# AdaLN block: Mamba mixer, then layers of windowed attention and feed-forward

A Trainium2 kernel in raw Bass, and a series of changes to it. Each change is traced through the code, then its result is given.

The kernel runs one queue each for DMA, tensor, scalar, vector and pool work, and counting semaphores alone order them across engines. After a Mamba phase over four batches come two layers of attention; body number `I` is `l * NB + b`. Each body makes 17 passes that project queries, keys and values, rotate the queries and keys and normalise those of chunk 0, then 19 passes over 16 groups of window scores, while the feed-forward of the preceding body `J` is interleaved. One PSUM tensor of eight banks is shared by all steps, and SBUF views are carved from one arena, with `hs` lying inside the feed-forward buffer `gbuf`. Several semaphores start above zero, for example `qk_ok` at 1, and `halves_ok` at 2 so that the first waits on a free slot pass.

## The inputs

The reference program's inputs, by name, type and shape:

~~~text
L0_attn_x: float32 [4, 1024, 128]
L0_attn_ln_w: float32 [128]
L0_attn_ln_b: float32 [128]
L0_attn_W_in: float32 [128, 512]
L0_attn_conv_w: float32 [256, 1, 4]
L0_attn_conv_b: float32 [256]
L0_attn_W_xproj: float32 [256, 136]
L0_attn_W_dt: float32 [8, 256]
L0_attn_b_dt: float32 [256]
L0_attn_A_log: float32 [256, 64]
L0_attn_D: float32 [256]
L0_attn_W_out: float32 [256, 128]
L0_ffn_wqkv: float32 [2, 128, 1536]
L0_ffn_q_scale: float32 [2, 64]
L0_ffn_k_scale: float32 [2, 64]
L0_ffn_wo: float32 [2, 512, 128]
L0_ffn_ln_g: float32 [2, 128]
L0_ffn_ln_b: float32 [2, 128]
L0_ffn_w1: float32 [2, 128, 682]
L0_ffn_b1: float32 [2, 682]
L0_ffn_w2: float32 [2, 341, 128]
L0_ffn_b2: float32 [2, 128]
L0_c: float32 [4, 128]
L0_wmod: float32 [128, 768]
~~~

## The kernel

This version passes the check below. Parts that the changes do not touch are left out, as marked.

~~~python
from contextlib import ExitStack
import numpy as np
import concourse.bass as bass
from concourse import mybir
F32 = mybir.dt.float32
BF16 = mybir.dt.bfloat16
ALU = mybir.AluOpType
ACT = mybir.ActivationFunctionType
AX = mybir.AxisListType.X
P = 128
NB = 4
L = 1024
BANK = 512
NC2 = L // BANK
D = 128
HALVES = 2
DI = HALVES * P
NS = 64
TAPS = 4
RANK = D // 16
GRP = 32
NG = 2 * NS // GRP
LAYERS = 2
HEADS = 8
DH = 64
WIN = 64
NW = L // WIN
PAIRS = HEADS // 2
INNER = HEADS * DH
HID = int(D * 4 * 2 / 3)
FB = 3
FROWS = [min(P, HID - P * f) for f in range(FB)]
TOK = L // P
BLOCKS = 2 * PAIRS
STEPS = NC2 * BLOCKS
QUAD = 4
GROUPS = PAIRS * NW // QUAD
CQ = NW // NC2
TILES = BANK // P
LAG = 3
EPS = 1e-5
GELU = "gelu_and_others"
EXP = "exp_and_others"
LOG = "natural_log"
LN2 = float(np.log(2.0))
NORM_SHIFT = 20
LN_SLACK = 2e-7
class Steps:
    def __init__(self, eng, sem):
        self.eng, self.sem, self.base, self.k, self.outer = eng, sem, 0, 0, []
    def done(self, inst):
        inst.then_inc(self.sem, 1)
        self.k += 1
    def wait(self):
        self.eng.wait_ge(self.sem, self.base + self.k)
    def enter(self, var, per):
        self.outer.append((self.base, self.k, per))
        self.base, self.k = self.base + self.k + var * per, 0
    def leave(self, times):
        base, k, per = self.outer.pop()
        assert self.k == per, (self.k, per)
        self.base, self.k = base, k + per * times
def inv_bank(f):
    return 5 if f >= BLOCKS else 6 + f % 2
LN_AT = {3: ("dev", 0), 5: ("var", 0), 7: ("norm", 0), 8: ("dev", 1), 10: ("var", 1), 12: ("norm", 1)}
FFN_AT = {1: ("ag", 0, 0), 2: ("ag", 0, 1), 3: ("ag", 0, 2), 7: ("w2", 0, 0),
          8: ("ag", 1, 0), 9: ("ag", 1, 1), 10: ("ag", 1, 2), 16: ("w2", 1, 0)}
GELU_AT = {4: 0, 12: 1}
WO_AT = 11
NORM_AT = (8, 10, 11)
INV_AT = (13, 14, 15, 16)
FINAL_AT = {3: (0,), 4: (1, 2), 5: (3,), 6: (4,), 7: (5,), 8: (6,), 9: (7,)}
VECS = {"ln_w": 1, "ln_b": 1, "c": NB, "conv_b": HALVES, "b_dt": HALVES, "D": HALVES, "qk": 4 * LAYERS,
        "ln_g": LAYERS, "ln_b2": LAYERS, "b2": LAYERS, "b1": 2 * FB * LAYERS}
def adaln_block(nc, x, vecs, W_in, conv_w, W_xproj, W_dt, A_log, W_out, wqkv, wo, w1, w2, wmod,
                k_ident, k_centre, k_heads, k_spread, k_select, k_mask, k_tables, out):
    with ExitStack() as ctx:
        def sb(name, shape, dt=F32):
            return ctx.enter_context(nc.sbuf_tensor(name, shape, dt))
        def sem(name):
            return ctx.enter_context(nc.semaphore(name))
        ps = ctx.enter_context(nc.psum_tensor("ps", [P, 8, BANK], F32))
        def banks(first, n=NC2, rows=slice(0, P)):
            return ps[rows, first:first + n, :].rearrange("p a b -> p (a b)")
# ... lines 85 to 106 left out
        ARENA = 44100
        arena = sb("arena", [P, ARENA])
        used = [0]
        def carve(n):
            a = arena[:, used[0]:used[0] + n]
            used[0] += n
            assert used[0] <= ARENA, used[0]
            return a
        def carve3(a, n):
            return carve(a * n).rearrange("p (a n) -> p a n", a=a)
# ... lines 117 to 133 left out
        A = carve3(HALVES, NS)
# ... lines 135 to 141 left out
        BC_BANKS = (4, 6, 2, 0)
        def left(g, rows):
            return hC[g // 2][rows, g % 2, :]
        used[0] = 0
        w_qkv = carve(3 * INNER)
        w_rot = carve(2 * INNER)
        w_o = carve3(PAIRS, D)
        w_1 = carve(2 * HID)
        w_2 = carve3(FB, D)
        heads = carve3(BLOCKS, 3 * GRP)
        unhead = carve(BLOCKS * P // 2).bitcast(BF16).rearrange("p (a n) -> p a n", a=BLOCKS)
        mask = carve(BANK).bitcast(BF16).rearrange("p (a n) -> p a n", a=2)
        tables = carve3(4, L)
        gbuf = carve(FB * BANK)
        hs = gbuf[:, 0:L]
        abuf = carve(PAIRS * BANK)
        qraw = [t.rearrange("p (a n) -> p a n", a=PAIRS) for t in (abuf, carve(PAIRS * BANK))]
        qbd = carve(PAIRS * NW * P).rearrange("p (a w n) -> p a w n", a=PAIRS, w=NW)
        kT = carve(PAIRS * (L + WIN)).rearrange("p (a n) -> p a n", a=PAIRS)
        vtok = carve3(NW, INNER)
        oT = carve3(PAIRS, BANK)
        qcos = carve3(2, BANK)
# ... lines 164 to 170 left out
        nparts = carve(BANK // 2).bitcast(BF16)
        smax = carve3(2, QUAD)
        ssum = carve3(2, QUAD)
        srec = carve3(2, QUAD)
        xend = qbd.rearrange("p a w n -> p (a w n)")[:, 0:NB * L].rearrange("p (b n) -> p b n", b=NB)
        fs = lnA
        fdev, fsq = lnB[:, 0:BANK], lnB[:, BANK:]
        fin = lnC[:]
        x1_dram = nc.dram_tensor("x1_parked", (P, NB, L), F32, kind="Internal").ap()
        names = """consts_in mod_in mamba_in select_in silu_c mod_ps mod_sb consts_ok prep_ok a_ok
            x_in ln_dev ln_sq ln_var_ps ln_eps ln_rstd ln_bc ln_kept hres_ok xn_ok xc_ps z_ps u_ok zs_ok
            dtr_ps dtr_ok bc_ps bc_hi bc_r1 bc_mid bc_ok dt_ps sp_abs sp_x sp_y sp_ok du_ok
            b_ps dbu_ok c_ps c_ok da_ok h_ok hc_ok y_acc gated mix_ps x1_ok batch_ok
            ident16_ok attn_in wo_in ffn_in weights_ok hs_ok v_ps v_ok v_moved0 v_moved1 qk_ps sq_ok ss_ps halves_ok raw_ok
            norm_log norm_exp norm_min norm_hi norm_rest norm_mid norm_ok inv_ps qk_ok
            sim_ps max_ok shifted exp_ok sum_ok rsum_ok prob_ok pt_ps pt_ok o_ps o_ok wo_ps attn_ok fs_ok
            f_dev f_sq f_kept f_var f_eps f_rstd f_bc f_norm f_in ag_ps av_ok g_ok gelu_ok ff_ok w2_ps f_out
            parked x1_back end_ok stored
            vec_step act_step pool_step marks""".split()
        s = {n: sem(n) for n in names}
# ... lines 191 to 198 left out
        def attn_loads(l):
            return [(w_qkv, wqkv[l]), (tables, k_tables)]
        def ffn_loads(l):
            full = (FB - 1) * P
            return [(w_1, w1[l]),
                    (w_2[:, 0:FB - 1, :], w2[l, 0:full].rearrange("(a p) n -> p a n", p=P)),
                    (w_2[0:FROWS[-1], FB - 1, :], w2[l, full:HID])]
        N_ATTN, N_FFN = len(attn_loads(0)), len(ffn_loads(0))
        def passed(eng):
            eng.sem_inc(s["marks"], 1)
        def table(act, name):
            passed(act)
            act.preload_act_table_set(name)
        block = ctx.enter_context(nc.Block())
        N_LN_MAMBA = 3
        N_FIRST = 2
        @block.sync
        def _(sp):
            for dst, src in mod_loads:
                sp.dma_start(dst, src).then_inc(s["mod_in"], 16)
            for b in range(NB):
                sp.dma_start(xT[:, b, :], x[:, b, :]).then_inc(s["x_in"], 16)
            for dst, src in mamba_loads:
                sp.dma_start(dst, src).then_inc(s["mamba_in"], 16)
            for b in range(NB):
                sp.wait_ge(s["x1_ok"], NC2 * (b + 1))
                sp.dma_start(x1_dram[:, b, :], xT[:, b, :]).then_inc(s["parked"], 16)
            sp.wait_ge(s["batch_ok"], NC2 * NB + 1)
            sp.wait_ge(s["parked"], 16 * NB)
            for dst, src in phase_loads:
                sp.dma_start(dst, src).then_inc(s["consts_in"], 16)
            def move_values(I):
                for half in range(2):
                    sp.wait_ge(s["v_ok"], TOK * I + (half + 1) * TOK // 2 + 2)
                    w, end = half * CQ, (half + 1) * CQ
                    skip = 2 * (w == 0)
                    sp.dma_start(vtok[0:WIN, w + skip:end:2, :], vtok[WIN:P, w + skip - 1:end - 1:2, :])\
                        .then_inc(s[f"v_moved{half}"], 16)
                    sp.dma_start(vtok[WIN:P, w:end:2, :], vtok[0:WIN, w + 1:end:2, :]).then_inc(s[f"v_moved{half}"], 16)
            for l in range(LAYERS):
                if l:
                    sp.wait_ge(s["ss_ps"], STEPS * NB * l + 2)
                    sp.wait_ge(s["halves_ok"], STEPS * NB * l + 2)
                    sp.wait_ge(s["v_ps"], TOK * NB * l)
                for dst, src in attn_loads(l):
                    sp.dma_start(dst, src).then_inc(s["attn_in"], 16)
                if l:
                    sp.wait_ge(s["wo_ps"], NC2 * NB * l)
                sp.dma_start(w_o, wo[l].rearrange("(a p) n -> p a n", p=P)).then_inc(s["wo_in"], 16)
                move_values(l * NB)
                if l:
                    sp.wait_ge(s["w2_ps"], NC2 * NB * l)
                for dst, src in ffn_loads(l):
                    sp.dma_start(dst, src).then_inc(s["ffn_in"], 16)
                for b in range(1, NB):
                    move_values(l * NB + b)
            sp.wait_ge(s["attn_ok"], NC2 * LAYERS * NB)
            sp.dma_start(xend, x1_dram).then_inc(s["x1_back"], 16)
            for b in range(NB):
                sp.wait_ge(s["end_ok"], b + 1)
                sp.dma_start(out[:, b, :], xend[:, b, :]).then_inc(s["stored"], 16)
            sp.wait_ge(s["stored"], 16 * NB)
        @block.tensor
        def _(pe):
            def variances(bank, squares, t0):
                for t in range(TILES):
                    mm = pe.matmul(ps[:, bank, t:t + 1], squares[:, t0 + t * P:t0 + (t + 1) * P], mean_col[:],
                                   start=True, stop=True)
                return mm
            def on_all_rows(bank, ch):
                for t in range(TILES):
                    mm = pe.matmul(ps[:, bank, t * P:(t + 1) * P], rstd[:, ch, t:t + 1].broadcast_to([P, P]),
                                   ident[:], start=True, stop=True)
                return mm
            def deviations(src, ready, n):
                for ch in range(NC2):
                    pe.wait_ge(s[ready], n + (ch if ready != "x_in" else 0))
                    pe.matmul(ps[:, 4 + ch, :], centre[:], src(ch), start=True, stop=True)\
                        .then_inc(s["ln_dev"], 1)
            def ln_variances(q):
                for ch in range(NC2):
                    pe.wait_ge(s["ln_sq"], NC2 * q + ch + 1)
                    variances(6 + ch, lnB, ch * BANK).then_inc(s["ln_var_ps"], 1)
            def ln_roots(q):
                for ch in range(NC2):
                    pe.wait_ge(s["ln_rstd"], NC2 * q + ch + 1)
                    on_all_rows(6 + ch, ch).then_inc(s["ln_bc"], 1)
            def chunk(ap, ch):
                return ap[:, ch * BANK:(ch + 1) * BANK]
# ... lines 288 to 311 left out
                def z_proj(m):
                    for ch in range(NC2):
                        o = ch * BANK + TAPS - 1
                        mm = pe.matmul(ps[:, 4 + 2 * m + ch, :], w_in[:, DI + m * P:DI + (m + 1) * P],
                                       xn[:, o:o + BANK], start=True, stop=True)
                    mm.then_inc(s["z_ps"], 1)
# ... lines 318 to 333 left out
                def dt_proj(m, first):
                    for ch in range(NC2):
                        mm = pe.matmul(ps[:, first + ch, :], w_dt[0:RANK, m * P:(m + 1) * P],
                                       chunk(dtr, ch), start=True, stop=True)
                    mm.then_inc(s["dt_ps"], 1)
# ... lines 339 to 354 left out
            def states(b, q, norms):
# ... lines 356 to 361 left out
                def spread_b(n, par, G):
                    pe.wait_ge(s["dbu_ok"], G + 1)
                    for ch in range(NC2):
                        mm = pe.matmul(ps[:, 4 + ch, :], select[0:3 * GRP, n, :],
                                       bcs[0:3 * GRP, par, ch * BANK:(ch + 1) * BANK], start=True, stop=True)
                    mm.then_inc(s["b_ps"], 1)
# ... lines 368 to 383 left out
                with pe.Fori(1, GRP - 1) as i:
                    G = b * NS + 2 * i + 1
# ... lines 386 to 393 left out
                G = b * NS + NS - 1
                spread_c(GRP - 1, 1, G)
                halves = [(k, m) for k in range(LAG + 1) for m in range(HALVES)]
                def last_sums(first, end):
                    for k, m in halves[first:end]:
                        sum_half((NS - 1 - LAG + k) % 2, G - LAG + k, m)
# ... lines 400 to 438 left out
            def project(I, st):
                ch, j = st // BLOCKS, st % BLOCKS
                col = (j % 2) * INNER + (j // 2) * P
                pe.wait_ge(s["halves_ok"], STEPS * I + st + 1)
                pe.matmul(ps[:, st % 2, :], w_qkv[:, col:col + P], chunk(hs, ch), start=True, stop=True)
                pe.matmul(ps[:, 2 + st % 2, :], w_rot[:, col:col + P], chunk(hs, ch),
                          start=True, stop=True).then_inc(s["qk_ps"], 1)
            def values(I, t):
                pe.wait_ge(s["v_ok"], TOK * I + t + 1)
                pe.matmul(ps[:, 6 + t % 2, :], hs[:, t * P:(t + 1) * P], w_qkv[:, 2 * INNER:],
                          start=True, stop=True).then_inc(s["v_ps"], 1)
            def norms(I, st):
                ch, j = st // BLOCKS, st % BLOCKS
                if j == 0 and ch:
                    pe.wait_ge(s["norm_log"], NC2 * I + ch)
                pe.wait_ge(s["sq_ok"], STEPS * I + st + 3)
                pe.matmul(ps[0:3 * GRP, 4, :], heads[:, j, :], qsq[:, st % 2, :],
                          start=(j == 0), stop=(j == BLOCKS - 1)).then_inc(s["ss_ps"], 1)
            def inverse(I, f):
                ch, j = f // BLOCKS, f % BLOCKS
                pe.wait_ge(s["norm_ok"], NC2 * I + ch + 1)
                if ch:
                    pe.wait_ge(s["qk_ok"], STEPS * I + f + 1)
                elif j > 1:
                    pe.wait_ge(s["qk_ok"], STEPS * I + f)
                else:
                    pe.wait_ge(s["v_ok"], TOK * (I + 1) + 2)
                pe.matmul(ps[:, inv_bank(f), :], unhead[0:3 * GRP, j, :], nparts[0:3 * GRP, :],
                          start=True, stop=True).then_inc(s["inv_ps"], 1)
            def scores(I, g):
                quad, hp = g // PAIRS, g % PAIRS
                ch = quad * QUAD // CQ
                pe.wait_ge(s["shifted"], GROUPS * I + g + 1)
                pe.wait_ge(s["qk_ok"], STEPS * I + ch * BLOCKS + 2 * hp + 3)
                pe.matmul(ps[:, g % 2, :], ident16[:], mask[:, min(quad, 1), :], start=True, stop=False,
                          skip_group_check=True)
                for i in range(QUAD):
                    w = quad * QUAD + i
                    mm = pe.matmul(ps[:, g % 2, i * P:(i + 1) * P], qbd[:, hp, w, :],
                                   kT[:, hp, w * WIN:(w + 2) * WIN], start=False, stop=True,
                                   skip_group_check=True)
                mm.then_inc(s["sim_ps"], 1)
            def turn(I, g):
                n = GROUPS * I + g
                pe.wait_ge(s["prob_ok"], n + 3)
                pe.wait_ge(s["pt_ok"], n + 1)
                for i in range(QUAD):
                    mm = pe.transpose(ps[:, 2 + g % 2, i * P:(i + 1) * P], pr[:, g % 2, i * P:(i + 1) * P],
                                      ident[:])
                mm.then_inc(s["pt_ps"], 1)
            def weigh(I, g):
                quad, hp = g // PAIRS, g % PAIRS
                n = GROUPS * I + g
                pe.wait_ge(s["pt_ok"], n + 3)
                pe.wait_ge(s[f"v_moved{quad * QUAD // CQ}"], 32 * (I + 1))
                pe.wait_ge(s["o_ok"], n + 1)
                for i in range(QUAD):
                    mm = pe.matmul(ps[:, 4, i * P:(i + 1) * P], vtok[:, quad * QUAD + i, hp * P:(hp + 1) * P],
                                   pT[:, g % 2, i * P:(i + 1) * P], start=True, stop=True)
                mm.then_inc(s["o_ps"], 1)
            def out_proj(l, I, ch, bank):
                pe.wait_ge(s["wo_in"], 16 * (l + 1))
                pe.wait_ge(s["o_ok"], GROUPS * I + (ch + 1) * GROUPS // NC2 + 1)
                for hp in range(PAIRS):
                    mm = pe.matmul(ps[:, bank, :], w_o[:, hp, :], oT[:, hp, :],
                                   start=(hp == 0), stop=(hp == PAIRS - 1))
                mm.then_inc(s["wo_ps"], 1)
            def ffn_norm(J, step):
                if step not in LN_AT:
                    return
                what, ch = LN_AT[step]
                K = NC2 * J + ch
                if what == "dev":
                    pe.wait_ge(s["fs_ok"], J + 1)
                    if ch:
                        pe.wait_ge(s["f_in"], K)
                    pe.matmul(ps[:, 5, :], centre[:], chunk(fs, ch), start=True, stop=True).then_inc(s["f_dev"], 1)
                if what == "var":
                    pe.wait_ge(s["f_kept"], K + 1)
                    variances(5, fsq, 0).then_inc(s["f_var"], 1)
                if what == "norm":
                    pe.wait_ge(s["f_rstd"], K + 1)
                    on_all_rows(5, ch).then_inc(s["f_bc"], 1)
            def ffn_piece(l, J, step):
# ... lines 523 to 525 left out
                K = NC2 * J + ch
                if what == "ag":
                    rows, o = FROWS[f], f * P
                    pe.wait_ge(s["ffn_in"], 16 * N_FFN * (l + 1))
                    pe.wait_ge(s["f_in"], K + 1)
                    if f:
                        pe.wait_ge(s["av_ok"], FB * K + f)
# ... lines 533 to 544 left out
            def body(l, I, lj, J):
                pe.wait_ge(s["hs_ok"], I + 1)
                pe.wait_ge(s["pt_ok"], GROUPS * I + 2)
                for st in range(STEPS + 1):
                    if st < STEPS:
                        project(I, st)
                    if st == 1 and J is not None:
                        pe.wait_ge(s["attn_ok"], NC2 * J + 1)
                        out_proj(lj, J, 1, 5)
                    if st in INV_AT:
                        inverse(I, 2 * (st - min(INV_AT)))
                    if st < TOK:
                        values(I, st)
                    if st in INV_AT:
                        inverse(I, 2 * (st - min(INV_AT)) + 1)
                    if st >= 1:
                        norms(I, st - 1)
                    if J is not None:
                        ffn_norm(J, st)
                pe.wait_ge(s["qk_ok"], STEPS * I + BLOCKS + 1)
                if J is not None:
                    pe.wait_ge(s["f_in"], NC2 * (J + 1))
                scores(I, 0)
                for g in range(GROUPS + 3):
                    for j in FINAL_AT.get(g, ())[:1]:
                        inverse(I, BLOCKS + j)
                    if g + 1 < GROUPS:
                        scores(I, g + 1)
                    if g == WO_AT:
                        pe.wait_ge(s["qk_ok"], STEPS * (I + 1) + 1)
                        out_proj(l, I, 0, 5)
                    if 2 <= g < GROUPS + 2:
# ... lines 577 to 583 left out
            pe.wait_ge(s["select_in"], 48)
            pe.wait_ge(s["ident16_ok"], 1)
            for l in range(LAYERS):
                pe.wait_ge(s["weights_ok"], 6 * (l + 1))
                first = l * NB
                body(l, first, l - 1, first - 1 if l else None)
# ... lines 590 to 592 left out
            J = LAYERS * NB - 1
# ... lines 594 to 600 left out
        def _(act):
            own = Steps(act, s["act_step"])
            def ln_squares(q):
                for ch in range(NC2):
                    act.wait_ge(s["ln_dev"], NC2 * q + ch + 1)
                    act.activation(lnB[:, ch * BANK:(ch + 1) * BANK], ps[:, 4 + ch, :], ACT.Square)\
                        .then_inc(s["ln_sq"], 1)
            def ln_eps(q):
                for ch in range(NC2):
                    act.wait_ge(s["ln_var_ps"], NC2 * q + ch + 1)
                    act.activation(ln_var[:, ch, :], ps[:, 6 + ch, 0:TILES], ACT.Identity, bias=epsv[:, 0:1])\
                        .then_inc(s["ln_eps"], 1)
# ... lines 613 to 622 left out
            def prepare(b, norm):
# ... lines 624 to 639 left out
                def first_part(g):
                    act.wait_ge(s["bc_ps"], NG * b + g + 1)
                    act.copy(bcs[0:3 * GRP, g, :], banks(BC_BANKS[g], rows=slice(0, 3 * GRP))).then_inc(s["bc_hi"], 1)
                def second_part(g):
                    rows = slice(0, 2 * GRP)
                    act.wait_ge(s["bc_r1"], NG * b + g + 1)
                    act.copy(bcs[rows, g, :], left(g, rows)).then_inc(s["bc_mid"], 1)
                first_part(0)
                first_part(1)
# ... lines 649 to 657 left out
            def states(b):
                def state(n, par, G):
# ... lines 660 to 664 left out
                    act.wait_ge(s["hc_ok"], HALVES * (G + 1))
                    act.copy(Csb[par], banks(6)).then_inc(s["c_ok"], 1)
                act.wait_ge(s["sp_ok"], b + 1)
                table(act, EXP)
# ... lines 669 to 688 left out
            def squares(I, st):
                n = STEPS * I + st
                act.wait_ge(s["qk_ps"], n + 1)
                act.wait_ge(s["ss_ps"], n + 1)
                act.activation(qsq[:, st % 2, :], ps[:, st % 2, :], ACT.Square).then_inc(s["sq_ok"], 1)
            def value_copy(I, t):
                act.wait_ge(s["v_ps"], TOK * I + t + 1)
                act.copy(vtok[:, 2 * t + 1, :], ps[:, 6 + t % 2, :]).then_inc(s["v_ok"], 1)
            def norm_piece(I, ch, k):
                K = NC2 * I + ch
                rows = slice(0, 3 * GRP)
                if k == 0:
                    act.wait_ge(s["ss_ps"], STEPS * I + BLOCKS * (ch + 1) + 2)
                    if ch:
                        act.wait_ge(s["norm_ok"], K)
                    table(act, LOG)
                    act.activation(nlog[rows, :], ps[rows, 4, :], ACT.Ln, scale=float(2 ** NORM_SHIFT),
                                   bias=epsv[rows, 2:3]).then_inc(s["norm_log"], 1)
                    table(act, EXP)
                    act.wait_ge(s["norm_log"], K + 1)
                    act.activation(ninv[rows, :], nlog[rows, :], ACT.Exp, scale=-0.5,
                                   bias=epsv[rows, 3:4]).then_inc(s["norm_exp"], 1)
                if k == 1:
                    act.wait_ge(s["norm_min"], K + 1)
                    if ch:
                        act.wait_ge(s["inv_ps"], STEPS * I + BLOCKS)
                    act.copy(nparts[rows, :], ninv[rows, :]).then_inc(s["norm_hi"], 1)
                if k == 2:
                    act.wait_ge(s["norm_rest"], K + 1)
                    rows = slice(0, 2 * GRP)
                    act.copy(nparts[rows, :], nrest[rows, :]).then_inc(s["norm_mid"], 1)
            def exps(I, g):
                n = GROUPS * I + g
                act.wait_ge(s["shifted"], n + 3)
                act.wait_ge(s["prob_ok"], n + 1)
                act.activation(ex[:, g % 2, :], sc[:, g % 2, :], ACT.Exp).then_inc(s["exp_ok"], 1)
            def turned(I, g):
                n = GROUPS * I + g
                act.wait_ge(s["pt_ps"], n + 3)
                act.wait_ge(s["o_ps"], n + 1)
                act.copy(pT[:, g % 2, :], ps[:, 2 + g % 2, :]).then_inc(s["pt_ok"], 1)
            def heads_out(I, g):
                quad, hp = g // PAIRS, g % PAIRS
# ... lines 732 to 740 left out
            def ffn_norm(J, step):
                if step not in LN_AT:
                    return
                what, ch = LN_AT[step]
                K = NC2 * J + ch
                if what == "dev":
                    act.wait_ge(s["f_dev"], K + 1)
                    act.activation(fsq, ps[:, 5, :], ACT.Square).then_inc(s["f_sq"], 1)
                if what == "var":
                    act.wait_ge(s["f_var"], K + 1)
                    act.activation(ln_var[:, ch, :], ps[:, 5, 0:TILES], ACT.Identity, bias=epsv[:, 0:1])\
                        .then_inc(s["f_eps"], 1)
            def ffn_piece(l, J, step):
                if step in FFN_AT:
                    what, ch, f = FFN_AT[step]
                    K = NC2 * J + ch
# ... lines 757 to 764 left out
                if step in GELU_AT:
                    K = NC2 * J + GELU_AT[step]
                    act.wait_ge(s["g_ok"], FB * K + FB)
                    table(act, GELU)
                    act.activation(gbuf, gbuf, ACT.Gelu).then_inc(s["gelu_ok"], 1)
                    table(act, EXP)
            def body(I, lj, J):
                act.wait_ge(s["o_ps"], GROUPS * I + 2)
                for st in range(STEPS + 1):
                    if st < STEPS:
                        squares(I, st)
                    if st < TOK:
                        value_copy(I, st)
                    if st in NORM_AT:
                        norm_piece(I, 0, NORM_AT.index(st))
                    if st == STEPS:
                        norm_piece(I, 1, 0)
                    if J is not None:
                        ffn_norm(J, st)
                for g in range(GROUPS + 3):
# ... lines 785 to 808 left out
        def _(dve):
            own = Steps(dve, s["vec_step"])
            def ln_keep(q):
                for ch in range(NC2):
                    dve.wait_ge(s["ln_sq"], NC2 * q + ch + 1)
                    dve.tensor_copy(lnA[:, ch * BANK:(ch + 1) * BANK], ps[:, 4 + ch, :]).then_inc(s["ln_kept"], 1)
# ... lines 815 to 863 left out
            def hres_end(b, q):
                ln_end(hf[:, b, :], mod[:, 1, bass.ds(b, 1)], mod[:, 0, bass.ds(b, 1)], q, "hres_ok")
            def xn_end(q):
                ln_end(xn[:, TAPS - 1:], at["ln_w"], at["ln_b"], q, "xn_ok")
            def prepare(b, norm):
# ... lines 869 to 878 left out
                def rest(g):
                    rows = slice(0, 2 * GRP)
                    dve.wait_ge(s["bc_hi"], NG * b + g + 1)
                    dve.tensor_tensor(left(g, rows), banks(BC_BANKS[g], rows=rows), bcs[rows, g, :], ALU.subtract)\
                        .then_inc(s["bc_r1"], 1)
# ... lines 884 to 893 left out
                def softplus_end(m):
# ... lines 895 to 900 left out
                    own.wait()
                    dve.tensor_tensor(du[:, m, :], d, u[:, m, :], ALU.mult).then_inc(s["du_ok"], 1)
                series(0)
                rest(0)
# ... lines 905 to 910 left out
            def states(b):
                dve.wait_ge(s["du_ok"], HALVES * (b + 1))
                def inject(par, G):
                    dve.wait_ge(s["b_ps"], G + 1)
                    dve.wait_ge(s["h_ok"], G + 1)
                    bb2 = banks(4).unsqueeze(1).broadcast_to([P, HALVES, L])
                    dve.tensor_tensor(dBu[par], du, bb2, ALU.mult).then_inc(s["dbu_ok"], 1)
                def scan(par, G):
                    dve.wait_ge(s["dbu_ok"], G + 2)
# ... lines 920 to 925 left out
                with dve.Fori(0, GRP - 1) as i:
                    G = b * NS + 2 * i
# ... lines 928 to 931 left out
                G = b * NS + NS - 2
# ... lines 933 to 935 left out
            def finish(b, q, norms):
# ... lines 937 to 942 left out
                for ch in range(NC2):
                    z = zs[:, :, ch * BANK:(ch + 1) * BANK]
                    dve.tensor_tensor(z, y[:, :, ch, :], z, ALU.mult).then_inc(s["gated"], 1)
                if norms:
                    xn_end(q + 1)
                for ch in range(NC2):
# ... lines 949 to 952 left out
                    dve.scalar_tensor_tensor(xT[:, b, cols], lnA[:, cols], gate[:, 0, bass.ds(b, 1)],
                                             xT[:, b, cols], ALU.mult, ALU.add).then_inc(s["x1_ok"], 1)
            ln_keep(0)
            hres_end(0, 0)
# ... lines 957 to 959 left out
            OWN_PREPARE, OWN_FINISH = 6 * HALVES, (N_FIRST + 1) * NC2
# ... lines 961 to 972 left out
            ln_end(hf[:, NB - 1, :], mod[:, 4, NB - 1:NB], mod[:, 3, NB - 1:NB], q, "batch_ok")
            for name in ("halves_ok", "shifted"):
                dve.sem_inc(s[name], 2)
            for name in ("qk_ok", "f_out"):
                dve.sem_inc(s[name], 1)
            dve.wait_ge(s["batch_ok"], NC2 * NB + 1)
            dve.wait_ge(s["parked"], 16 * NB)
            dve.tensor_copy(ident16[:], ident[:]).then_inc(s["ident16_ok"], 1)
            dve.memset(kT[:, :, 0:WIN], 0.0)
            dve.memset(vtok[0:WIN, 0, :], 0.0)
            dve.memset(qbd, 0.0)
            dve.memset(gbuf, 0.0)
            def shift_to(dst, b):
                dve.tensor_copy(dst[0:DH, :], hf[0:DH, b, :])
                return dve.tensor_copy(dst[DH:P, 1:L], hf[DH:P, b, 0:L - 1])
            def halves(I, st):
                ch, j = st // BLOCKS, st % BLOCKS
                n = STEPS * I + st
                t = 2 * (j % 2)
                cols = slice(ch * BANK, (ch + 1) * BANK)
                dve.wait_ge(s["sq_ok"], n + 3)
                dve.wait_ge(s["raw_ok"], n + 1)
                dve.tensor_tensor(qcos[:, st % 2, :], ps[:, st % 2, :], tables[:, t, cols], ALU.mult)
                dve.tensor_tensor(qsin[:, st % 2, :], ps[:, 2 + st % 2, :], tables[:, t + 1, cols], ALU.mult)\
                    .then_inc(s["halves_ok"], 1)
            def norm_piece(I, ch, k):
                K = NC2 * I + ch
                rows = slice(0, 3 * GRP)
                if k == 0:
                    dve.wait_ge(s["norm_exp"], K + 1)
                    dve.tensor_scalar(ninv[rows, :], ninv[rows, :], 1e12, None, ALU.min).then_inc(s["norm_min"], 1)
                if k == 1:
                    dve.wait_ge(s["norm_hi"], K + 1)
                    dve.tensor_tensor(nrest[rows, :], ninv[rows, :], nparts[rows, :], ALU.subtract)\
                        .then_inc(s["norm_rest"], 1)
                if k == 2:
                    dve.wait_ge(s["norm_mid"], K + 1)
                    third = slice(GRP, 2 * GRP)
                    dve.tensor_tensor(nparts[third, :], nrest[third, :], nparts[third, :], ALU.subtract)\
                        .then_inc(s["norm_ok"], 1)
            def scaled(I, f):
                ch, j = f // BLOCKS, f % BLOCKS
                hp, n = j // 2, STEPS * I + f
                dve.wait_ge(s["inv_ps"], n + 1)
                dve.wait_ge(s["raw_ok"], n + 3)
                if j % 2:
                    kk = kT[:, hp, WIN + ch * BANK:WIN + (ch + 1) * BANK]
                    dve.tensor_tensor(kk, kk, ps[:, inv_bank(f), :], ALU.mult).then_inc(s["qk_ok"], 1)
                else:
                    for h in range(2):
                        rows = slice(h * DH, (h + 1) * DH)
                        win = "p (w i) -> p w i"
                        tt = dve.tensor_tensor(qbd[rows, hp, ch * CQ:(ch + 1) * CQ, h * WIN:(h + 1) * WIN],
                                               qraw[ch][rows, hp, :].rearrange(win, i=WIN),
                                               ps[rows, inv_bank(f), :].rearrange(win, i=WIN), ALU.mult)
                    tt.then_inc(s["qk_ok"], 1)
            def row_max(I, g):
                dve.wait_ge(s["sim_ps"], GROUPS * I + g + 1)
                dve.tensor_reduce(smax[:, g % 2, :], ps[:, g % 2, :].rearrange("p (w j) -> p w j", j=P),
                                  AX, ALU.max).then_inc(s["max_ok"], 1)
            def shift_in(I, g):
# ... lines 1034 to 1036 left out
                dve.tensor_tensor(sc[:, g % 2, :].rearrange("p (w j) -> p w j", j=P),
                                  ps[:, g % 2, :].rearrange("p (w j) -> p w j", j=P),
                                  smax[:, g % 2, :].unsqueeze(2).broadcast_to([P, QUAD, P]),
                                  ALU.subtract).then_inc(s["shifted"], 1)
            def row_sum(I, g):
                dve.wait_ge(s["exp_ok"], GROUPS * I + g + 3)
                dve.tensor_reduce(ssum[:, g % 2, :], ex[:, g % 2, :].rearrange("p (w j) -> p w j", j=P),
                                  AX, ALU.add).then_inc(s["sum_ok"], 1)
            def row_rec(I, g):
                n = GROUPS * I + g
                dve.wait_ge(s["sum_ok"], n + 1)
                dve.wait_ge(s["prob_ok"], n + 1)
                dve.reciprocal(srec[:, g % 2, :], ssum[:, g % 2, :]).then_inc(s["rsum_ok"], 1)
            def attn_add(I, b, ch, bank):
                cols = slice(ch * BANK, (ch + 1) * BANK)
                dve.wait_ge(s["wo_ps"], NC2 * I + ch + 1)
                dve.tensor_tensor(hf[:, b, cols], hf[:, b, cols], ps[:, bank, :], ALU.add).then_inc(s["attn_ok"], 1)
            def close(J, b):
                attn_add(J, b, 1, 5)
                dve.wait_ge(s["attn_ok"], NC2 * J + 2)
                passed(dve)
                dve.memset(fs[DH:P, 0:1], 0.0)
                shift_to(fs, b).then_inc(s["fs_ok"], 1)
            def ffn_norm(l, J, step):
                if step not in LN_AT:
                    return
                what, ch = LN_AT[step]
                K = NC2 * J + ch
                if what == "dev":
                    dve.wait_ge(s["f_sq"], K + 1)
                    dve.tensor_copy(fdev, ps[:, 5, :]).then_inc(s["f_kept"], 1)
                if what == "norm":
                    dve.wait_ge(s["f_kept"], K + 1)
                    dve.wait_ge(s["f_bc"], K + 1)
                    dve.tensor_tensor(fdev, fdev, ps[:, 5, :], ALU.mult).then_inc(s["f_norm"], 1)
                    dve.wait_ge(s["f_norm"], K + 1)
                    dve.tensor_scalar(fin[:, ch * BANK:(ch + 1) * BANK], fdev, at["ln_g"][:, l:l + 1],
                                      at["ln_b2"][:, l:l + 1], ALU.mult, ALU.add).then_inc(s["f_in"], 1)
            def ffn_piece(l, J, b, step):
                ll = bass.ds(l, 1)
# ... lines 1077 to 1079 left out
                K = NC2 * J + ch
# ... lines 1081 to 1088 left out
                    dve.scalar_tensor_tensor(hf[:, b, cols], ps[:, 6, :], at["b2"][:, ll], hf[:, b, cols],
                                             ALU.add, ALU.add).then_inc(s["f_out"], 1)
            def body(l, b, I, lj, bj, J):
                if l:
                    dve.wait_ge(s["f_out"], NC2 * (I - NB + 1) + 1)
                    passed(dve)
                dve.memset(hs[DH:P, 0:1], 0.0)
                shift_to(hs, b).then_inc(s["hs_ok"], 1)
                dve.wait_ge(s["prob_ok"], GROUPS * I + 2)
                for st in range(STEPS + 1):
                    if st in INV_AT:
                        scaled(I, 2 * (st - min(INV_AT)))
                    if st < STEPS:
                        halves(I, st)
                    if st == 1 and J is not None:
                        close(J, bj)
                    if st - 1 in NORM_AT:
                        norm_piece(I, 0, NORM_AT.index(st - 1))
                    if st in INV_AT:
                        scaled(I, 2 * (st - min(INV_AT)) + 1)
                    if J is not None:
                        ffn_norm(lj, J, st)
                dve.wait_ge(s["raw_ok"], STEPS * (I + 1) + 2)
                for g in range(GROUPS + 3):
                    if 1 <= g <= GROUPS:
# ... lines 1114 to 1128 left out
            for l in range(LAYERS):
                first = l * NB
                dve.wait_ge(s["attn_in"], 16 * N_ATTN * (l + 1))
                dve.wait_ge(s["consts_in"], 16 * len(phase_loads))
                for t in range(4):
                    dve.tensor_scalar(tables[:, t, :], tables[:, t, :], qv[:, l, t:t + 1], None, ALU.mult)\
                        .then_inc(s["weights_ok"], 1)
                dve.wait_ge(s["weights_ok"], 6 * (l + 1))
                body(l, 0, first, l - 1, NB - 1, first - 1 if l else None)
                passed(dve)
                with dve.Fori(1, NB) as b:
                    body(l, b, first + b, l, b - 1, first + b - 1)
            J = LAYERS * NB - 1
# ... lines 1142 to 1148 left out
            for b in range(NB):
                dve.scalar_tensor_tensor(xend[:, b, :], hf[:, b, :], gate[:, 1, b:b + 1], xend[:, b, :],
                                         ALU.mult, ALU.add).then_inc(s["end_ok"], 1)
        @block.gpsimd
        def _(pool):
            def inverse_root(ch, var_ready, n, done):
                pool.wait_ge(s[var_ready], n)
                pool.tensor_tensor(rstd[:, ch, :], ln_var[:, ch, :], minus_half[:, 0:1].broadcast_to([P, TILES]),
                                   ALU.pow).then_inc(s[done], 1)
            def layer_norm(q):
                for ch in range(NC2):
                    inverse_root(ch, "ln_eps", NC2 * q + ch + 1, "ln_rstd")
# ... lines 1161 to 1203 left out
            pool.wait_ge(s["parked"], 16 * NB)
            pool.dma_start(unhead[0:3 * GRP], k_spread).then_inc(s["select_in"], 16)
            pool.dma_start(mask, k_mask).then_inc(s["select_in"], 16)
            def raw(I, st):
                ch, j = st // BLOCKS, st % BLOCKS
                hp, n = j // 2, STEPS * I + st
                dst = kT[:, hp, WIN + ch * BANK:WIN + (ch + 1) * BANK] if j % 2 else qraw[ch][:, hp, :]
                pool.wait_ge(s["halves_ok"], n + 3)
                pool.tensor_tensor(dst, qcos[:, st % 2, :], qsin[:, st % 2, :], ALU.add).then_inc(s["raw_ok"], 1)
            def probs(I, g):
                n = GROUPS * I + g
                pool.wait_ge(s["rsum_ok"], n + 1)
                pool.wait_ge(s["pt_ps"], n + 1)
                pool.tensor_tensor(pr[:, g % 2, :].rearrange("p (w j) -> p w j", j=P),
                                   ex[:, g % 2, :].rearrange("p (w j) -> p w j", j=P),
                                   srec[:, g % 2, :].unsqueeze(2).broadcast_to([P, QUAD, P]),
                                   ALU.mult).then_inc(s["prob_ok"], 1)
            def ffn_norm(J, step):
                if step in LN_AT and LN_AT[step][0] == "var":
                    ch = LN_AT[step][1]
                    inverse_root(ch, "f_eps", NC2 * J + ch + 1, "f_rstd")
            def ffn_piece(J, step):
                for at_step, ch in GELU_AT.items():
                    K = NC2 * J + ch
# ... lines 1228 to 1243 left out
            for l in range(LAYERS):
                first = l * NB
                pool.wait_ge(s["attn_in"], 16 * N_ATTN * (l + 1))
                w4 = w_qkv[:, 0:2 * INNER].rearrange("p (h a d) -> p h a d", a=2, d=DH // 2)
                r4 = w_rot.rearrange("p (h a d) -> p h a d", a=2, d=DH // 2)
                for a in range(2):
                    pool.tensor_copy(r4[:, :, a, :], w4[:, :, 1 - a, :]).then_inc(s["weights_ok"], 1)
                body(first, first - 1 if l else None)
                passed(pool)
# ... lines 1253 to 1258 left out
def columns(v):
    return np.ascontiguousarray(v.reshape(-1, P).T)
def packed_vectors(a):
    half = DH // 2
    qk = []
    for l in range(LAYERS):
        for name in ("L0_ffn_q_scale", "L0_ffn_k_scale"):
            v = a[name][l]
            qk += [np.tile(v, 2), np.tile(np.concatenate([v[half:], v[:half]]), 2)]
# ... lines 1268 to 1308 left out
def kernel(**inputs):
# ... lines 1310 to 1318 left out
    args = [nc.dram_tensor("in_" + n, a.shape, mybir.dt.from_np(a.dtype), kind="ExternalInput").ap()
            for n, a in arrays.items()]
    y = nc.dram_tensor("out_y", (D, NB, L), F32, kind="ExternalOutput").ap()
# ... lines 1322 to 1325 left out
~~~

## The check

Each version is built for the chip and then run in the instruction-level simulator with its race detector on. The run must end, and the outputs must be finite and agree with the reference within bounds. A version can fail by a data race (a PSUM bank conflict among them), a semaphore race, a deadlock, NaN or inf, wrong values, a read of memory that it has not written, or a refusal by the build. The simulator fills memory that was never written with NaN and refuses most reads of bytes that still belong to an earlier tile.

## Change 1, to the kernel above

~~~diff
--- before.py
+++ after.py
@@ -552,6 +552,8 @@
                         pe.wait_ge(s["attn_ok"], NC2 * J + 1)
                         out_proj(lj, J, 1, 5)
                     if st in INV_AT:
+                        if st == min(INV_AT) and J is not None:
+                            pe.wait_ge(s["f_in"], NC2 * (J + 1))
                         inverse(I, 2 * (st - min(INV_AT)))
                     if st < TOK:
                         values(I, st)
@@ -561,9 +563,7 @@
                         norms(I, st - 1)
                     if J is not None:
                         ffn_norm(J, st)
-                pe.wait_ge(s["qk_ok"], STEPS * I + BLOCKS + 1)
-                if J is not None:
-                    pe.wait_ge(s["f_in"], NC2 * (J + 1))
+                pe.wait_ge(s["v_ok"], TOK * (I + 1) + 2)
                 scores(I, 0)
                 for g in range(GROUPS + 3):
                     for j in FINAL_AT.get(g, ())[:1]:
@@ -1024,7 +1024,7 @@
                         win = "p (w i) -> p w i"
                         tt = dve.tensor_tensor(qbd[rows, hp, ch * CQ:(ch + 1) * CQ, h * WIN:(h + 1) * WIN],
                                                qraw[ch][rows, hp, :].rearrange(win, i=WIN),
-                                               ps[rows, inv_bank(f), :].rearrange(win, i=WIN), ALU.mult)
+                                               ps[rows, 5, :].rearrange(win, i=WIN), ALU.mult)
                     tt.then_inc(s["qk_ok"], 1)
             def row_max(I, g):
                 dve.wait_ge(s["sim_ps"], GROUPS * I + g + 1)
~~~

The change moves the `f_in` wait before the first `inverse`, replaces the `qk_ok` wait before `scores(I, 0)` by one on `v_ok`, and makes `scaled` read bank 5 for even `j`. Two things are to be checked: whether `scores(I, 0)` writes bank 0 only after `halves` has read it, and whether `inverse` writes the bank that `scaled` reads for every `f`.

`inverse(I, 7)` at step 16 precedes `scores(I, 0)` on the tensor queue and waits for `qk_ok` at 16·I + 7. As `qk_ok` starts at 1, that count includes `scaled(I, 5)`, which the Vector queue issues at step 15 behind `halves(I, 14)` and `halves(I, 15)`. The Trainium skill, page "PSUM — Partial Sum Buffer", calls the VectorE queue strict FIFO, so the last reads of banks 0 and 1 are over before `scores(I, 0)` writes bank 0.

`inv_bank(f)` returns 5 only for `f` of 8 and above, and `6 + f % 2` below. For `f` = 0, 2, 4 and 6 `inverse` writes bank 6, while `scaled` reads `ps[rows, 5, :]`. From body 1 on, bank 5 then holds the layer-norm root that `on_all_rows(5, ch)` put there at step 12; in body 0 it holds what the Mamba phase left.

The next write of bank 5, `inverse(I, 8)`, waits for 16·I + 9, so the read is ordered. It takes the wrong factor: the chunk 0 queries of all four head pairs miss their inverse norm.

Verdict: it gives wrong values.

Result: the version gave wrong values.

~~~text
output 0 (4, 1024, 128): relative error 1.160e+00 (under 2e-2 is asked for); farthest at (0, 18, 35): 170.12269592285156 for 1.6955277919769287
~~~

## Change 2, to the kernel above

~~~diff
--- before.py
+++ after.py
@@ -561,9 +561,7 @@
                         norms(I, st - 1)
                     if J is not None:
                         ffn_norm(J, st)
-                pe.wait_ge(s["qk_ok"], STEPS * I + BLOCKS + 1)
-                if J is not None:
-                    pe.wait_ge(s["f_in"], NC2 * (J + 1))
+                pe.wait_ge(s["v_ok"], TOK * (I + 1) + 2)
                 scores(I, 0)
                 for g in range(GROUPS + 3):
                     for j in FINAL_AT.get(g, ())[:1]:
~~~

The change replaces the `qk_ok` and `f_in` waits in front of `scores(I, 0)` by one wait on `v_ok`. Two things are to be checked: whether the remaining waits let `scores` write banks 0 and 1 only after `halves` has read them, and whether banks 5, 6 and 7 are rewritten only after `ffn_norm` and `scaled` have read them.

`halves` reads bank `st % 2`, last at steps 14 and 15. `inverse(I, 7)` stands before `scores(I, 0)` on the tensor queue and waits for `qk_ok` at 16·I + 7, which with a start of 1 includes `scaled(I, 5)`. The Vector queue issues that behind `halves(I, 15)`, and the Trainium skill, page "PSUM — Partial Sum Buffer", states that this queue is strict FIFO. The squares' reads are covered too: `norms(I, 15)` waits for `sq_ok`. Banks 0 and 1 are free.

Bank 5 is next written by `inverse(I, 8)`, which waits for 16·I + 9, so `scaled(I, 7)` is done. Before any `scaled` the Vector queue passed `dve.wait_ge(s["f_norm"], K + 1)` at step 12, so the read by `ffn_norm` has completed.

For banks 6 and 7, `inverse(I, f)` with `f` from 2 to 7 waits until `scaled(I, f - 2)` is done. `FFN_AT` begins at step 1, where `scores(I, 2)` comes first and waits for `shifted` at 16·I + 3. That is `shift_in(I, 0)`, issued after `scaled(I, 7)`. The `v_ok` count was already required by `inverse(I, 0)`.

Verdict: it passes the check.

Result: the version passed the check.

## Change 3, on top of change 2

~~~diff
--- before.py
+++ after.py
@@ -457,13 +457,8 @@
             def inverse(I, f):
                 ch, j = f // BLOCKS, f % BLOCKS
                 pe.wait_ge(s["norm_ok"], NC2 * I + ch + 1)
-                if ch:
-                    pe.wait_ge(s["qk_ok"], STEPS * I + f + 1)
-                elif j > 1:
-                    pe.wait_ge(s["qk_ok"], STEPS * I + f)
-                else:
-                    pe.wait_ge(s["v_ok"], TOK * (I + 1) + 2)
-                pe.matmul(ps[:, inv_bank(f), :], unhead[0:3 * GRP, j, :], nparts[0:3 * GRP, :],
+                pe.wait_ge(s["qk_ok"], STEPS * I + f + 1)
+                pe.matmul(ps[:, 5, :], unhead[0:3 * GRP, j, :], nparts[0:3 * GRP, :],
                           start=True, stop=True).then_inc(s["inv_ps"], 1)
             def scores(I, g):
                 quad, hp = g // PAIRS, g % PAIRS
@@ -552,6 +547,8 @@
                         pe.wait_ge(s["attn_ok"], NC2 * J + 1)
                         out_proj(lj, J, 1, 5)
                     if st in INV_AT:
+                        if st == min(INV_AT) and J is not None:
+                            pe.wait_ge(s["f_in"], NC2 * (J + 1))
                         inverse(I, 2 * (st - min(INV_AT)))
                     if st < TOK:
                         values(I, st)
@@ -1015,14 +1012,14 @@
                 dve.wait_ge(s["raw_ok"], n + 3)
                 if j % 2:
                     kk = kT[:, hp, WIN + ch * BANK:WIN + (ch + 1) * BANK]
-                    dve.tensor_tensor(kk, kk, ps[:, inv_bank(f), :], ALU.mult).then_inc(s["qk_ok"], 1)
+                    dve.tensor_tensor(kk, kk, ps[:, 5, :], ALU.mult).then_inc(s["qk_ok"], 1)
                 else:
                     for h in range(2):
                         rows = slice(h * DH, (h + 1) * DH)
                         win = "p (w i) -> p w i"
                         tt = dve.tensor_tensor(qbd[rows, hp, ch * CQ:(ch + 1) * CQ, h * WIN:(h + 1) * WIN],
                                                qraw[ch][rows, hp, :].rearrange(win, i=WIN),
-                                               ps[rows, inv_bank(f), :].rearrange(win, i=WIN), ALU.mult)
+                                               ps[rows, 5, :].rearrange(win, i=WIN), ALU.mult)
                     tt.then_inc(s["qk_ok"], 1)
             def row_max(I, g):
                 dve.wait_ge(s["sim_ps"], GROUPS * I + g + 1)
~~~

The change puts every `inverse` result in bank 5, makes each `inverse` wait on `qk_ok` for the preceding `scaled`, and adds an `f_in` wait before the first. Two things are to be checked: whether bank 5 has no pending reader whenever `inverse` writes it, and whether the `qk_ok` and `f_in` waits can always be met by what the Vector engine issues earlier.

Before step 13 bank 5 serves `out_proj` and the layer norm of `J`. The last of these reads is the `f_norm` multiply for chunk 1; the Vector queue waits for it before it issues the `f_in` increment. The tensor queue waits for `f_in` at 2·(J + 1) before `inverse(I, 0)`. In body 0 there is no `J`, and `norm_ok` follows the Vector and Scalar work of the Mamba phase. From then on `inverse(I, f)` waits for `qk_ok` at 16·I + f + 1; with a start of 1 that is `scaled(I, f - 1)` done, the only reader. `out_proj(l, I, 0, 5)` waits for all 16.

The Vector queue issues `ffn_norm` for step 12 before `scaled(I, 0)`, and its inputs come from tensor steps up to 12, so `f_in` needs no `inverse`. For `f` = 1, 3, 5 and 7, `scaled(I, f - 1)` opens a Vector pass and needs the preceding `inverse` and `raw`. For `f` = 2, 4 and 6, one `halves` stands in between, at steps 13, 14 and 15; its projection is already issued, and its squares need `norms` from two steps earlier. For `f` = 0 the count is met by the start value or by the preceding body's `out_proj` wait, and from `f` = 8 on the wait is unchanged. Each wait rests on work already issued, so no circle forms.

Verdict: it passes the check.

Result: the version passed the check.

## Change 4, on top of change 2

~~~diff
--- before.py
+++ after.py
@@ -1015,7 +1015,7 @@
                 dve.wait_ge(s["raw_ok"], n + 3)
                 if j % 2:
                     kk = kT[:, hp, WIN + ch * BANK:WIN + (ch + 1) * BANK]
-                    dve.tensor_tensor(kk, kk, ps[:, inv_bank(f), :], ALU.mult).then_inc(s["qk_ok"], 1)
+                    dve.tensor_tensor(kk, kk, ps[:, 5, :], ALU.mult).then_inc(s["qk_ok"], 1)
                 else:
                     for h in range(2):
                         rows = slice(h * DH, (h + 1) * DH)
~~~

The change makes `scaled` read `ps[:, 5, :]` instead of `ps[:, inv_bank(f), :]` when `j` is odd, and leaves `inverse` as it is. Two things are to be checked: whether bank 5 holds the output of `inverse(I, f)` for every odd `f` when `scaled` reads it, and whether no other matmul writes bank 5 during that read.

`inverse` writes `ps[:, inv_bank(f), :]`, and `inv_bank(f)` is 5 for `f` of 8 and above and `6 + f % 2` below. For `f` = 9, 11, 13 and 15 the bank is 5 and the read agrees. For `f` = 1, 3, 5 and 7 the output goes to bank 7, yet `scaled` now multiplies `kk` by `ps[:, 5, :]`. The wait on `inv_ps` is met by a matmul into another bank.

Bank 5 was last written by `on_all_rows(5, ch)` at step 12, for chunk 1 of the feed-forward norm of `J`; in body 0 it still holds values from the Mamba phase, whose `spread_b` writes banks 4 and 5. The next writer is `inverse(I, 8)`, which waits for `qk_ok` at 16·I + 9, so `scaled(I, 7)` is done. No matmul overlaps the read, and the contents are finite and stable.

The chunk 0 keys, columns `WIN` to `WIN + 511` of `kT` in every head pair, therefore carry a factor unrelated to their own norms. Windows 0 to 7 score against them, and window 8 does so through its look-back, so the output is wrong.

Verdict: it gives wrong values.

Result: the version gave wrong values.

~~~text
output 0 (4, 1024, 128): relative error 1.340e+00 (under 2e-2 is asked for); farthest at (0, 379, 48): -176.6546630859375 for 5.935468673706055
~~~
